# A change to a kernel

A Trainium2 kernel in raw Bass. Each change is traced through the code before it is run; then its result is given, and at the end why.

## The inputs

From the reference program:

~~~python
kernel_name = 'mk_pixart_resid_d1_seqx_r4_e6dc56'
~~~

The reference program's inputs, by name, type and shape:

~~~text
x: float32 [4, 512, 256]
cond_1024: float32 [4, 256]
ctx_1024: float32 [4, 512, 256]
mask_BxS_bf0: bool [4, 512]
mask_BxS2_bf0: bool [4, 512]
L0_xcond_n1_w: float32 [6, 512, 256]
L0_xcond_n1_b: float32 [6, 512]
L0_xcond_n2_w: float32 [6, 512, 256]
L0_xcond_n2_b: float32 [6, 512]
L0_xcond_n3_w: float32 [6, 512, 256]
L0_xcond_n3_b: float32 [6, 512]
L0_xcond_qkv_w: float32 [6, 768, 256]
L0_xcond_so_w: float32 [6, 256, 256]
L0_xcond_cq_w: float32 [6, 256, 256]
L0_xcond_ck_w: float32 [6, 256, 256]
L0_xcond_cv_w: float32 [6, 256, 256]
L0_xcond_co_w: float32 [6, 256, 256]
L0_xcond_f1_w: float32 [6, 1024, 256]
L0_xcond_f1_b: float32 [6, 1024]
L0_xcond_f2_w: float32 [6, 256, 1024]
L0_xcond_f2_b: float32 [6, 256]
L0_ffn_router_w: float32 [256, 8]
L0_ffn_router_b: float32 [8]
L0_ffn_w1: float32 [8, 256, 512]
L0_ffn_b1: float32 [8, 512]
L0_ffn_w2: float32 [8, 512, 256]
L0_ffn_b2: float32 [8, 256]
~~~

## The kernel

This version passes the check below. Parts that the changes do not touch are left out, as marked.

~~~python
from contextlib import ExitStack
import numpy as np
import concourse.bass as bass
from concourse import mybir
F32, BF16, U8, U32 = mybir.dt.float32, mybir.dt.bfloat16, mybir.dt.uint8, mybir.dt.uint32
ALU, ACT, AX = mybir.AluOpType, mybir.ActivationFunctionType, mybir.AxisListType.X
NL, D, H, DFF, HD = 6, 256, 16, 1024, 16
B, S = 4, 512
T = B * S
NE, FE, CAP = 8, 512, 640
P = 128
KD = D // P
TT = S // P
NT = T // P
CT = CAP // P
NJ = 2 * B
EPS = 1e-5
ROW = D + 4
PAD_DMAS = NE + 1
RING2 = 2
# ... lines 21 to 43 stand in the diff
K_PARTS = (0, 1, 0, 2, 1, 0)
NPROD = len(Q_PARTS)
HALF = 64
BLOCK = NPROD // 2 * HD
FIRST_ROWS = BLOCK + 1
# ... lines 49 to 56 stand in the diff
    def __init__(self):
        self.layer = 0
    def at(self, count, per_layer):
        return count + self.layer * per_layer
    def jobs(self, k, per_job):
        return self.at(k * per_job, NJ * per_job)
def is_cross(k):
    return k % NJ >= B
def head_of(g, i):
    return H // 2 * (i // 2) + 2 * g + i % 2
def first_rows(e):
    return HALF * e
def second_rows(e):
    return HALF * (1 - e)
def run_slots(eng, place, head0, slot):
    head0()
    slot(0, p2=False, p1=True, tail=False, head=True)
    slot(1, p2=True, p1=True, tail=False, head=True)
    with eng.Fori(0, NL - 1) as layer:
        place.layer = layer
        for k in range(2, 2 + NJ):
            slot(k, p2=True, p1=True, tail=True, head=True)
    place.layer = NL - 2
    for k in range(2 + NJ, 2 * NJ):
        slot(k, p2=True, p1=True, tail=True, head=k + 1 < 2 * NJ)
    slot(2 * NJ, p2=True, p1=False, tail=True, head=False)
    slot(2 * NJ + 1, p2=False, p1=False, tail=True, head=False)
def build(nc, a, out):
    with ExitStack() as top:
        sb = lambda name, shape, dt=F32: top.enter_context(nc.sbuf_tensor(name, shape, dt))
# ... lines 87 to 90 left out
        eps = sb("eps", [P, 1])
        maskrow = sb("maskrow", [2 * B, S], BF16)
        rows = nc.dram_tensor("expert_rows", (NE * CAP + 2 * T, ROW), F32, kind="Internal").ap()
        acc = nc.dram_tensor("token_sums", (T + CAP, D), F32, kind="Internal").ap()
        s_pad = top.enter_context(nc.semaphore("empty_rows_set"))
        with ExitStack() as attention:
            stack = lambda name: attention.enter_context(nc.sbuf_tensor(name, [P, H, S], BF16))
            qs = [stack(f"qstack{i}") for i in range(2)]
# ... lines 99 to 104 left out
def prepare(nc, a, x, mod, ident, identb, eps, maskrow, qs, ks, condT, nb):
    with ExitStack() as ctx:
        sb = lambda name, shape, dt=F32: ctx.enter_context(nc.sbuf_tensor(name, shape, dt))
        sem = lambda name: ctx.enter_context(nc.semaphore(name))
# ... lines 109 to 117 left out
        ps = ctx.enter_context(nc.psum_tensor("pps", [P, 2, 512], F32))
# ... lines 119 to 133 left out
        def _(sp):
            for i in range(NT // TT):
                tiles = slice(TT * i, TT * (i + 1))
                sp.dma_start(x[:, tiles, :], a["x"].rearrange("(t p) d -> p t d", p=P)[:, tiles, :]).then_inc(s_x[i], 16)
# ... lines 138 to 145 left out
        def _(pool):
# ... lines 147 to 149 left out
            pool.memset(eps[:, :], EPS).then_inc(s_const, 1)
# ... lines 151 to 156 left out
            for i in range(2):
                for e in range(2):
                    heads = slice(8 * e, 8 * e + 8)
                    first, second = first_rows(e) + 32, second_rows(e) + 32
                    pool.memset(pairs_of(qs[i][first:first + 32, heads, :]), TWO_ONES).then_inc(s_rows, 1)
                    pool.memset(pairs_of(qs[i][second:second + 32, heads, :]), 0.0).then_inc(s_rows, 1)
                    pool.memset(pairs_of(ks[i][first:first + 32, heads, :]), 0.0).then_inc(s_rows, 1)
                    pool.memset(pairs_of(ks[i][second:second + 32, heads, :]), TWO_ONES).then_inc(s_rows, 1)
# ... lines 165 to 180 left out
        def _(act):
# ... lines 182 to 184 left out
            nc.scalar.activation(lnv[:, :], mv[:, :, 1], ACT.Ln, bias=eps[:, 0:1]).then_inc(s_rs, 1)
# ... lines 186 to 188 left out
            nc.scalar.activation(gb[:, :], ps[:, 0, :], ACT.Copy).then_inc(s_gbc, 1)
        @blk.vector
        def _(dve):
# ... lines 192 to 207 left out
            nc.vector.tensor_scalar(ve[:, :], mv[:, :, 1], EPS, None, ALU.add).then_inc(s_rs, 1)
            dve.wait_ge(s_rs, 3)
            link(nc.vector.scalar_tensor_tensor(t1[:, :], y0[:, :], -0.5, y0[:, :], ALU.mult, ALU.mult))
            link(nc.vector.tensor_tensor(t1[:, :], t1[:, :], ve[:, :], ALU.mult))
            link(nc.vector.scalar_tensor_tensor(y0[:, :], t1[:, :], 1.5, y0[:, :], ALU.add, ALU.mult))
            for t in range(NT):
                ins = nc.vector.tensor_scalar(x[:, t, :], x[:, t, :], mv[:, t, 0:1], y0[:, t:t + 1],
                                              ALU.subtract, ALU.mult)
# ... lines 216 to 218 left out
            link(nc.vector.tensor_scalar(maskrow[:, :], mask8[:, :].bitcast(U8), MASKED, None, ALU.mult))
# ... lines 220 to 223 left out
def modulation(nc, mod, nb, bank, g, m):
    w = min(4, 3 * NL - 4 * g)
    src = bank[:, m * P:m * P + 32 * w].rearrange("p (j c) -> p j c", j=w)[:, :, 0:B]
    return nc.vector.scalar_tensor_tensor(mod[:, 4 * g:4 * g + w, m, :], src, 1.0 if m < 2 else 0.0,
                                          nb[:, 4 * g:4 * g + w, m:m + 1].to_broadcast([P, w, B]), ALU.add, ALU.add)
def layers(nc, a, x, mod, ident, identb, eps, maskrow, rows, acc, s_pad, qs, ks, condT, nb):
    with ExitStack() as ctx:
        sb = lambda name, shape, dt=F32: ctx.enter_context(nc.sbuf_tensor(name, shape, dt))
        sem = lambda name: ctx.enter_context(nc.semaphore(name))
# ... lines 233 to 238 left out
        parts = [sb(f"parts{w}", [P, 2, KD, S], BF16) for w in range(2)]
        low = sb("low", [P, KD, S], BF16)
        ropep = sb("ropep", [P, 4, S])
        rot = sb("rot", [P, KD, S])
        prob = sb("prob", [P, 8, S])
        v = [sb(f"v{b}", [P, TT, VROW]) for b in range(2)]
# ... lines 245 to 255 stand in the diff
        nw2 = [wide(wf1[:, :, :], 2), wide(wf2[:, :, :], 2)]
        nw4 = wcross[:, :, :, :].rearrange("p a k o -> p (a k o)").rearrange("p (i k o) -> p i k o", i=2, k=KD)
        norm_weights = {1: [nw1[:, i] for i in range(4)], 2: [nw2[i // 2][:, i % 2] for i in range(4)],
                        3: [nw2[i // 2][:, i % 2] for i in range(4)], 4: [nw4[:, i] for i in range(2)]}
        cos = sb("cos", [P, S])
        sin = sb("sin", [P, S])
        negmax = sb("negmax", [P, 2, TT, H // 2])
# ... lines 263 to 275 stand in the diff
        ps2 = psum("ps2", RING2)
        psv = psum("psv", 1)
        side = psum("side", 1)
# ... lines 279 to 286 left out
        s_mload = [sem(f"shift_loaded{i}") for i in range(2)]
        s_nw = [sem(f"norm_weights_loaded{g}") for g in range(5)]
        s_vones = sem("v_ones_set")
        s_p1full = sem("scores_ready")
        s_p1free = sem("scores_reduced")
        s_p2full = sem("shifted_ready")
# ... lines 293 to 298 stand in the diff
        s_var = sem("variance_ready")
        s_ln = sem("log_ready")
        s_guess = sem("rstd_guess_ready")
        s_xnat = sem("normed_ready")
        s_rot = sem("rope_done")
        s_hi = sem("high_part_ready")
        s_r1 = sem("high_residual_ready")
        s_mid = sem("mid_part_ready")
# ... lines 307 to 312 stand in the diff
        SECOND_DMAS = 16 * 4
        PART_DMAS = 16 * NPROD
# ... lines 315 to 330 stand in the diff
            tail, head = k >= 2, k + 1 < 2 * NJ
            places = places_of(k)
            plan = {i: [] for i in range(2 * SLOT_UNITS)}
            for g, (at, at_T) in NORM_WEIGHTS.get(k, {}).items():
                plan[at].append(("G", g))
                plan[at_T].append(("GT", g))
            if k == -1:
                plan[0] = [(w, c) for w in ("HT", "HQ", "HK") for c in range(2)]
                return plan
            def put(*names):
                for name in names:
# ... lines 342 to 348 stand in the diff
                put("HT", "HQ", "HK")
            if p2:
                plan[places["M"][1]].append(("M", 1))
            if p1:
                plan[places["M"][0]].append(("M", 0))
            if is_ffn(k):
                put("LT", "F1", "F2")
            return plan
        number, start = {}, {}
        for k in range(-1, 2 * NJ + 2):
# ... lines 359 to 362 left out
        assert start[2 + NJ] - start[2] == CHUNKS_PER_LAYER
        def wait_filled(eng, place, k, what, c):
            eng.wait_ge(s_full, place.at(number[(k, what, c)] + 1, CHUNKS_PER_LAYER))
        def wait_read(eng, place, k, what, c):
            eng.wait_ge(s_read, place.at(number[(k, what, c)] + 1, CHUNKS_PER_LAYER))
        def cross_before(j):
            return (j // NJ) * B + max(0, j % NJ - B) if j > 0 else 0
        def norm_index(k, what):
            return min(k + 1, 2 * NJ) + (what == "LT" and k + 1 < 2 * NJ) + cross_before(k - 2)
        def norms(place, k, what, add=0):
            return place.at(norm_index(k, what) + add, NJ + B)
        def norm_row(k, what):
            if what == "LT":
                j = k - 2
                return 3 * (j // NJ) + 2, j % B
            j = k + 1
            return 3 * (j // NJ) + (1 if is_cross(j) else 0), j % B
        @blk.sync
        def _(sp):
            place = Place()
            def at_layer(name, k):
                layer = place.layer + k // NJ
# ... lines 385 to 389 left out
            def load_cross_ffn(k):
                for i in range(4):
                    sp.dma_start(wcross[:, i, :, :], at_layer("wcross", k)[:, i].rearrange("l (k p) o -> p (l k) o", p=P)).then_inc(s_wcross, 16)
                sp.dma_start(wf1[:, :, :], at_layer("f1T", k).rearrange("l (k p) o -> p (l k) o", p=P)).then_inc(s_wffn, 16)
# ... lines 394 to 405 stand in the diff
                    for hf in range(2):
                        sp.wait_ge(s_first[hf], place.jobs(j, FIRST_DMAS))
                        sp.wait_ge(s_second[hf], place.jobs(j, SECOND_DMAS))
                sp.wait_ge((s_hi, s_mid, s_low)[part], place.jobs(j, 2) + w + 1)
# ... lines 410 to 413 left out
            def load_first(j, hf):
                if j >= 2:
                    sp.wait_ge(s_p2full, place.jobs(j - 2, 64) + 32 * (hf + 1))
                row = j % NJ
                for e in range(2):
                    at = first_rows(e)
                    heads = slice(8 * e + 4 * hf, 8 * e + 4 * hf + 4)
                    for w, stack in enumerate((qs, ks)):
                        sp.dma_start(stack[j % 2][at:at + BLOCK, heads, :],
                                     bounce[w][0:NPROD // 2].rearrange("r (c h) n -> (r c) h n", h=H)[:, heads, :]).then_inc(s_first[hf], 16)
                    sp.dma_start(ks[j % 2][at + BLOCK:at + BLOCK + 1, heads, :],
                                 maskrow[row:row + 1, None, :].to_broadcast([1, 4, S])).then_inc(s_first[hf], 16)
            def load_second(j, hf):
                for e in range(2):
                    at = second_rows(e)
                    heads = slice(8 * e + 4 * hf, 8 * e + 4 * hf + 4)
                    for w, stack in enumerate((qs, ks)):
                        sp.dma_start(stack[j % 2][at:at + BLOCK, heads, :],
                                     bounce[w][NPROD // 2:NPROD].rearrange("r (c h) n -> (r c) h n", h=H)[:, heads, :]).then_inc(s_second[hf], 16)
            def write_and_load(j):
# ... lines 434 to 438 left out
                for w in range(2):
                    sp.wait_ge(s_bounce[w], place.jobs(j + 1, PART_DMAS))
# ... lines 441 to 452 left out
            def slot(k, p2, p1, tail, head):
                side_done = place.at(start[k], CHUNKS_PER_LAYER)
                for g in NORM_WEIGHTS.get(k, {}):
# ... lines 456 to 461 stand in the diff
                if head and is_cross(k + 1):
                    wait_filled(sp, place, k, "HV", 1)
                    b = (k + 1) % B
                    sp.dma_start(ctxT[:, :, :], a["ctxT"].rearrange("(k p) n -> p k n", p=P)[:, :, b * S:(b + 1) * S]).then_inc(s_ctx, 16)
                if k % NJ == 6 and k < NJ:
# ... lines 467 to 477 stand in the diff
                e = k - NJ - 2
                if 0 <= e < NE:
                    sp.dma_start(rows[e * CAP:(e + 1) * CAP, :], a["empty"]).then_inc(s_pad, 16)
                if e == 0:
                    sp.dma_start(acc[T:T + CAP, :], a["empty"][:, 0:D]).then_inc(s_pad, 16)
            run_slots(sp, place, head0, slot)
# ... lines 484 to 489 stand in the diff
                if j or w:
                    pool.wait_ge(s_mid, done)
                    pool.wait_ge(s_low, done)
                nc.gpsimd.tensor_tensor(rot[:, 0, :], ropep[:, 0, :], ropep[:, 1, :], ALU.subtract).then_inc(s_rot, 1)
                nc.gpsimd.tensor_tensor(rot[:, 1, :], ropep[:, 2, :], ropep[:, 3, :], ALU.add).then_inc(s_rot, 1)
# ... lines 495 to 497 left out
                if w == 1:
                    pool.wait_ge(s_bounce[0], place.jobs(j + 1, PART_DMAS))
                elif j:
                    pool.wait_ge(s_bounce[1], place.jobs(j, PART_DMAS))
                nc.gpsimd.tensor_tensor(low[:, :, :], rot[:, :, :], parts[w][:, 1, :, :], ALU.subtract).then_inc(s_low, 1)
# ... lines 503 to 509 stand in the diff
                if tail and is_cross(k - 2):
                    j = k - 2
                    tiles = slice(TT * (j % B), TT * (j % B + 1))
                    pool.wait_ge(s_xnat, norms(place, k, "LT", 1))
# ... lines 514 to 519 stand in the diff
            place = Place()
            def begin(k, what, c):
                n = number[(k, what, c)]
                if n >= 1:
                    pe.wait_ge(s_read, place.at(n, CHUNKS_PER_LAYER))
                return side[:, 0, :]
            def transposes(bank, tiles):
                for i, tile in enumerate(tiles):
                    tr = nc.tensor.transpose(bank[:, i * P:(i + 1) * P], tile, ident[:, :])
                tr.then_inc(s_full, 1)
            def project_T(bank, w, act_T, m):
                for k in range(KD):
                    mm = nc.tensor.matmul(bank, w[:, k, m * P:(m + 1) * P], act_T[:, k, :], start=(k == 0), stop=(k == KD - 1))
                mm.then_inc(s_full, 1)
            def project(bank, w, act_T, t0, nk):
                for i in range(2):
                    t = t0 + i
                    for k in range(nk):
                        mm = nc.tensor.matmul(bank[:, i * D:(i + 1) * D], act_T[:, k, t * P:(t + 1) * P], w[:, k, :],
# ... lines 539 to 557 stand in the diff
                    if c == 0:
                        pe.wait_ge(s_xnat, norms(place, k, what, 1))
                    transposes(begin(k, what, c), [xnat[:, t, c * P:(c + 1) * P] for t in range(TT)])
                elif what in ("HQ", "HK", "HV"):
                    j = k if what == "HV" else k + 1
                    i = ("HQ", "HK", "HV").index(what)
                    if i == 0 and c == 0:
                        wait_read(pe, place, k, "HT", 0)
                        wait_read(pe, place, k, "HT", 1)
                        pe.wait_ge(s_wcross if is_cross(j) else s_wself, place.at(64 * (j // NJ + 1), 64))
# ... lines 568 to 571 left out
                    if i < 2:
                        project_T(begin(k, what, c), w, src, c)
                    else:
                        project(begin(k, what, c), w, src, 2 * c, KD)
                elif what == "G":
                    pe.wait_ge(s_nw[c], 16 * len(norm_weights[c]))
                    bank = begin(k, what, c)
                    for kk in range(KD):
                        for i in range(4):
                            weights = norm_weights[c][min(i, len(norm_weights[c]) - 1)]
                            mm = nc.tensor.matmul(bank[32 * i:32 * i + 32, :], condT[:, kk, :], weights[:, kk, :],
                                                  start=(kk == 0), stop=(kk == KD - 1))
                    mm.then_inc(s_full, 1)
                elif what == "GT":
                    wait_read(pe, place, k, "G", c)
                    transposes(begin(k, what, c), [gb[:, m * P:(m + 1) * P] for m in range(4)])
                elif what == "M":
                    j = k - 1 if c == 1 else k
                    pe.wait_ge(s_mpart, place.jobs(j, 2) + c + 1)
                    bank = begin(k, what, c)
                    for t in range(TT):
                        mm = nc.tensor.matmul(bank[0:16, t * P:(t + 1) * P], mpart[:, c, t, :, :, :].rearrange("p e a b -> p (e a b)"),
                                              identb[:, :], start=True, stop=True)
                    mm.then_inc(s_full, 1)
                elif what == "F1":
                    th, cc = divmod(c, 4)
                    if c == 0:
                        wait_read(pe, place, k, "LT", 0)
                        wait_read(pe, place, k, "LT", 1)
                        pe.wait_ge(s_wffn, place.at(64 * ((k - 2) // NJ + 1), 64))
                    bank = begin(k, what, c)
# ... lines 603 to 608 left out
                    mm.then_inc(s_full, 1)
                elif what == "F2":
# ... lines 611 to 613 left out
                    bank = begin(k, what, c)
                    for f in range(FT):
                        mm = nc.tensor.matmul(bank[:, 0:D], hT[th][:, f, t * P:(t + 1) * P], wf2[:, f, :], start=(f == 0), stop=(f == FT - 1))
                    mm.then_inc(s_full, 1)
            def pass2(j, u, i):
                g, kt = divmod(u, TT)
                q, kk = qs[j % 2], ks[j % 2]
                if u % 8 == 0 and i == 0:
                    pe.wait_ge(s_second[u // 8], place.jobs(j + 1, SECOND_DMAS))
                    pe.wait_ge(s_mload[u // 8], place.jobs(j + 1, 32))
                h, n = head_of(g, i), 4 * u + i
                if j > 0 or n >= RING2:
                    pe.wait_ge(s_prob, place.jobs(j, 64) + n - 1)
                nc.tensor.matmul(ps2[:, n % RING2, :], kk[0:ROWS, h, kt * P:(kt + 1) * P], q[0:ROWS, h, :],
                                 start=True, stop=True).then_inc(s_p2full, 1)
            def pv(j, u):
                g, kt = divmod(u, TT)
                if kt == 0 and (j > 0 or u > 0):
                    pe.wait_ge(s_os, place.jobs(j, 4) + g)
                pe.wait_ge(s_prob, place.jobs(j, 64) + 4 * u + 4)
# ... lines 634 to 638 left out
            def pass1(j, n):
                m, t = divmod(n, TT)
                if n % 16 == 0:
                    pe.wait_ge(s_first[n // 16], place.jobs(j + 1, FIRST_DMAS))
                if j > 0 or n >= 2:
                    pe.wait_ge(s_p1free, place.jobs(j, PAIRS) + n - 1)
                for e in range(2):
                    rows = slice(first_rows(e), first_rows(e) + FIRST_ROWS)
                    mm = nc.tensor.matmul(ps1[:, 2 * (n % 2) + e, :], qs[j % 2][rows, 8 * e + m, t * P:(t + 1) * P],
# ... lines 648 to 653 left out
            def slot(k, p2, p1, tail, head):
                plan = slot_chunks(k)
                for u in range(SLOT_UNITS):
                    if p2:
                        pass2(k - 1, u, 0)
                    if p1:
                        pass1(k, 2 * u)
                        pass1(k, 2 * u + 1)
                    if p2:
# ... lines 663 to 665 left out
                    if p2:
                        pass2(k - 1, u, 2)
                    if u and p2:
                        pv(k - 1, u - 1)
                    elif u == 0 and tail:
                        pv(k - 2, SLOT_UNITS - 1)
                    if p2:
# ... lines 673 to 677 left out
        def _(act):
            place = Place()
            act.preload_act_table_set(EXP_SET)
            def exp(j, u, i):
                n = 4 * u + i
                act.wait_ge(s_p2full, place.jobs(j, 64) + n + 1)
                if i == 0 and (j > 0 or u >= 2):
                    act.wait_ge(s_pv, place.jobs(j, 16) + u - 1)
# ... lines 686 to 693 stand in the diff
                act.wait_ge(s_var, norms(place, k, what, 1))
                nc.scalar.activation(lnv[:, :], mv[:, :, 1], ACT.Ln, bias=eps[:, 0:1]).then_inc(s_ln, 1)
                act.wait_ge(s_ln, norms(place, k, what, 1))
                nc.scalar.activation(y0[:, :], lnv[:, :], ACT.Exp, scale=-0.5).then_inc(s_guess, 1)
            def modulate(k, what, c):
# ... lines 699 to 708 left out
                nc.scalar.activation((nT if what == "LT" else xnT)[:, c, :], side[:, 0, :], ACT.Identity, scale=g, bias=be).then_inc(s_read, 1)
            def hi(j, w):
                act.wait_ge(s_rot, place.jobs(j, 4) + 2 * w + 2)
                if j > 0:
                    act.wait_ge(s_bounce[w], place.jobs(j, PART_DMAS))
                nc.scalar.activation(parts[w][:, 0, :, :], rot[:, :, :], ACT.Copy).then_inc(s_hi, 1)
            def mid(j, w):
                act.wait_ge(s_r1, place.jobs(j, 2) + w + 1)
                nc.scalar.activation(parts[w][:, 1, :, :], rot[:, :, :], ACT.Copy).then_inc(s_mid, 1)
            def gelu(k, th):
                wait_read(act, place, k, "F1", 4 * th + 3)
                nc.scalar.activation(hT[th][:, :, :], hT[th][:, :, :], ACT.Gelu).then_inc(s_gelu, 1)
                act.preload_act_table_set(EXP_SET)
            def side_work(k, what, c):
# ... lines 723 to 731 stand in the diff
                elif what == "HV":
                    wait_filled(act, place, k, what, c)
                    if k >= 2:
                        act.wait_ge(s_pv, place.jobs(k - 1, 16))
                    dst = v[k % 2][:, 2 * c:2 * c + 2, 0:H * (HD + 1)].rearrange("p t (h e) -> p t h e", h=H)[:, :, :, 0:HD]
                    nc.scalar.activation(dst, bank.rearrange("p (t h d) -> p t h d", t=2, h=H), ACT.Copy).then_inc(s_read, 1)
                elif what == "M":
                    j = k - 1 if c == 1 else k
                    wait_filled(act, place, k, what, c)
                    if j > 0:
                        act.wait_ge(s_mload[c], place.jobs(j, 32))
                    nc.scalar.activation(mrow[:, c, :], bank[0:16, :], ACT.Copy).then_inc(s_read, 1)
            def head0():
                rstd_guess(-1, "HT")
                for c in range(2):
                    modulate(-1, "HT", c)
# ... lines 748 to 751 left out
            def slot(k, p2, p1, tail, head):
                plan = slot_chunks(k)
                ffn = is_ffn(k)
                places = places_of(k)
                splits = places["SPLIT"]
                for at in range(2 * SLOT_UNITS):
                    u, half = divmod(at, 2)
                    if p2:
                        exp(k - 1, u, 2 * half)
                        exp(k - 1, u, 2 * half + 1)
                    if half == 1:
                        if u == 0 and tail:
                            copy_group(k, k - 2, TT - 1)
                        elif u and p2 and u % TT == 0:
# ... lines 766 to 768 left out
                    for of, what, steps in norm_steps(k):
                        if at == steps["guess"]:
                            rstd_guess(of, what)
                    if head and at in splits:
                        step, n = divmod(splits.index(at), 2)[::-1]
                        (hi, mid)[step](k + 1, n)
                    if ffn and at in places["GELU"]:
                        gelu(k, places["GELU"].index(at))
            run_slots(act, place, head0, slot)
        @blk.vector
        def _(dve):
            place = Place()
            steps = [0]
            def step(ins):
                steps[0] += 1
                ins.then_inc(s_dve, 1)
                return steps[0]
            def wait_step(n):
                dve.wait_ge(s_dve, place.at(n, DVE_PER_LAYER))
            def stats(k, what, t):
                j = k - 2 if what == "LT" else k + 1
# ... lines 790 to 797 stand in the diff
            def aggregate(what):
                wait_step(steps[0])
                nc.vector.memset(fence_at[:, :], 0.0)
                for t in range(TT):
                    n = step(nc.vector.bn_aggr(mv[:, t, :], st[:, t, :]))
                wait_step(n)
                nc.vector.tensor_scalar(ve[:, :], mv[:, :, 1], EPS, None, ALU.add).then_inc(s_var, 1)
            def normalise(k, what):
                j = k - 2 if what == "LT" else k + 1
                dve.wait_ge(s_guess, norms(place, k, what, 1))
                wait_step(step(nc.vector.scalar_tensor_tensor(lnv[:, :], y0[:, :], -0.5, y0[:, :], ALU.mult, ALU.mult)))
                wait_step(step(nc.vector.tensor_tensor(lnv[:, :], lnv[:, :], ve[:, :], ALU.mult)))
                wait_step(step(nc.vector.scalar_tensor_tensor(y0[:, :], lnv[:, :], 1.5, y0[:, :], ALU.add, ALU.mult)))
            def normed(k, what, t):
                j = k - 2 if what == "LT" else k + 1
                ins = nc.vector.tensor_scalar(xnat[:, t, :], x[:, TT * (j % B) + t, :], mv[:, t, 0:1], y0[:, t:t + 1],
                                              ALU.subtract, ALU.mult)
                if t == TT - 1:
                    ins.then_inc(s_xnat, 1)
            def maximum(j, n):
                m, t = divmod(n, TT)
                dve.wait_ge(s_p1full, place.jobs(j, PAIRS) + n + 1)
# ... lines 820 to 822 left out
            def shift_parts(j, hf):
                dve.wait_ge(s_p1free, place.jobs(j, PAIRS) + 16 * (hf + 1))
                by_side = lambda ap: ap[:, hf, :, :].rearrange("p t (e j) -> p t e j", e=2)
                wait_step(step(nc.vector.tensor_copy(mpart[:, hf, :, :, 0, :], by_side(negmax))))
# ... lines 827 to 842 stand in the diff
                            dve.wait_ge(s_table, 32)
                        else:
                            dve.wait_ge(s_rot, place.jobs(j, 4) + 2 * w)
                    first, second = (cos, sin) if c == 0 else (sin, cos)
                    nc.vector.tensor_tensor(ropep[:, c, :], bank, first[:, :], ALU.mult)
                    nc.vector.tensor_tensor(ropep[:, 2 + c, :], bank, second[:, :], ALU.mult).then_inc(s_read, 1)
                elif what == "GT":
                    for m in range(4):
                        ins = modulation(nc, mod, nb, bank, c, m)
                    ins.then_inc(s_read, 1)
                elif what == "F1":
                    th, cc = divmod(c, 4)
                    for i in range(2):
                        f = 2 * cc + i
                        ins = nc.vector.tensor_scalar(hT[th][:, f, :], bank[:, i * D:(i + 1) * D], f1b[:, f:f + 1], None, ALU.add)
                    ins.then_inc(s_read, 1)
                elif what == "F2":
# ... lines 860 to 863 left out
                    nc.vector.tensor_tensor(x[:, t, :], x[:, t, :], bank[:, 0:D], ALU.add).then_inc(s_read, 1)
                else:
                    j = k - 2
                    t0 = TT * (j % B) + 2 * c
                    nc.vector.tensor_tensor(x[:, t0:t0 + 2, :], x[:, t0:t0 + 2, :], bank.rearrange("p (t d) -> p t d", t=2),
                                            ALU.add).then_inc(s_read, 1)
            def head0():
                for t in range(TT):
                    stats(-1, "HT", t)
                aggregate("HT")
                normalise(-1, "HT")
                for t in range(TT):
                    normed(-1, "HT", t)
                for w, name in enumerate(("HQ", "HK")):
# ... lines 878 to 883 left out
                    nc.vector.tensor_tensor(rot[:, 1, :], ropep[:, 2, :], ropep[:, 3, :], ALU.add).then_inc(s_rot, 1)
# ... lines 885 to 890 left out
            def slot(k, p2, p1, tail, head):
                if k == 2:
                    steps_at_loop[0] = steps[0]
# ... lines 894 to 899 stand in the diff
                    if p1 and half == 0:
                        maximum(k, at)
                        if both:
# ... lines 903 to 912 stand in the diff
                                stats(of, what, t)
                        if at == norm["aggregate"]:
                            aggregate(what)
                        if at == norm["newton"]:
                            normalise(of, what)
                        for t in range(TT):
                            if at == norm["tiles"][t]:
                                normed(of, what, t)
                if p1:
                    shift_parts(k, 1)
            steps_at_loop = [0]
            run_slots(dve, place, head0, slot)
def experts(nc, a, x, ident, eps, out, rows, acc, s_pad):
    with ExitStack() as ctx:
        sb = lambda name, shape, dt=F32: ctx.enter_context(nc.sbuf_tensor(name, shape, dt))
        sem = lambda name: ctx.enter_context(nc.semaphore(name))
# ... lines 929 to 964 left out
        at = sb("at", [P, 2, NT])
# ... lines 966 to 968 left out
        ps = ctx.enter_context(nc.psum_tensor("eps8", [P, 8, 512], F32))
# ... lines 970 to 1002 left out
        PARTS = [(e, h) for e in range(NE) for h in range(2)]
        tiles_of = lambda h: range(3) if h == 0 else range(3, CT)
        @blk.sync
        def _(sp):
            x_tiles = a["x"].rearrange("(t p) d -> p t d", p=P)
            for i in range(NT // TT):
                tiles = slice(TT * i, TT * (i + 1))
                sp.dma_start(xin[:, tiles, :], x_tiles[:, tiles, :]).then_inc(s_xin[i], 16)
            sp.dma_start(rw[:, :, :], a["rw"].rearrange("(k p) e -> p k e", p=P)).then_inc(s_small, 16)
            sp.dma_start(rb[:, :], a["rb"].to_broadcast([P, NE])).then_inc(s_small, 16)
            sp.dma_start(token[:, :], a["token"]).then_inc(s_small, 16)
            sp.dma_start(b1[:, :, :], a["b1"]).then_inc(s_small, 16)
            sp.dma_start(b2[:, :, :].rearrange("p e d -> p (e d)"), a["b2"].to_broadcast([P, NE * D])).then_inc(s_small, 16)
# ... lines 1016 to 1020 left out
            for i in range(NT // TT):
                tiles = slice(TT * i, TT * (i + 1))
                sp.wait_ge(s_sum, i + 1)
                sp.dma_start(acc[0:T, :].rearrange("(t p) d -> p t d", p=P)[:, tiles, :], x[:, tiles, :]).then_inc(s_acc, 16)
# ... lines 1025 to 1041 left out
        def _(pool):
# ... lines 1043 to 1056 left out
            for e in range(NE):
                pool.wait_ge(s_xg[e % 3], 16 * (e // 3 + 1))
                for j in range(CT):
# ... lines 1060 to 1062 left out
                    pool.indirect_dma_start(acc, bass.IndirectOffsetOnAxis(xg[:, e % 3, j, D:D + 1].bitcast(U32), 0), yb[:, e % 2, j, :], None,
                                            compute_op=ALU.add).then_inc(s_add, 16)
        @blk.tensor
        def _(pe):
# ... lines 1067 to 1110 left out
            def outputs(n):
                e, h = PARTS[n]
                tiles = list(tiles_of(h))
                for i, j in enumerate(tiles):
                    m = 3 * e + j // 2 if h == 0 else 3 * e + 2
                    bank = ps[:, 6 + m % 2, :]
# ... lines 1117 to 1136 left out
        def _(act):
            act.preload_act_table_set(EXP_SET)
            act.wait_ge(s_var, 1)
            nc.scalar.activation(lnv[:, :], mv[:, :, 1], ACT.Ln, bias=eps[:, 0:1]).then_inc(s_ln, 1)
            act.wait_ge(s_ln, 1)
            nc.scalar.activation(y0[:, :], lnv[:, :], ACT.Exp, scale=-0.5).then_inc(s_guess, 1)
            for n in range(NT // TT * KD):
                tt, k = divmod(n, KD)
                act.wait_ge(s_zTf, n + 1)
                nc.scalar.activation(zT[:, k, tt * S:(tt + 1) * S], ps[:, n % 2, :], ACT.Copy).then_inc(s_zTr, 1)
# ... lines 1147 to 1156 left out
            def gated(n):
                e, h = PARTS[n]
                act.wait_ge(s_gate, e + 1)
                for j in tiles_of(h):
                    act.wait_ge(s_yr, 3 * e + j // 2 + 1 if h == 0 else 3 * e + 3)
                    nc.scalar.activation(yb[:, e % 2, j, :], yb[:, e % 2, j, :], ACT.Copy, scale=gate[:, e, j:j + 1]).then_inc(s_yg, 1)
# ... lines 1163 to 1168 left out
        def _(dve):
            steps = [0]
            def link(ins):
                steps[0] += 1
                ins.then_inc(s_d, 1)
                dve.wait_ge(s_d, steps[0])
# ... lines 1175 to 1181 left out
            for i in range(NT // TT):
                tiles = slice(TT * i, TT * (i + 1))
                dve.wait_ge(s_xin[i], 16)
                nc.vector.tensor_tensor(x[:, tiles, :], x[:, tiles, :], xin[:, tiles, :], ALU.add).then_inc(s_sum, 1)
# ... lines 1186 to 1188 left out
            nc.vector.tensor_scalar(ve[:, :], mv[:, :, 1], EPS, None, ALU.add).then_inc(s_var, 1)
# ... lines 1190 to 1194 left out
            for t in range(NT):
                nc.vector.tensor_scalar(zrow[:, t, 0:D], x[:, t, :], mv[:, t, 0:1], y0[:, t:t + 1],
                                        ALU.subtract, ALU.mult).then_inc(s_z, 1)
# ... lines 1198 to 1218 left out
            nc.vector.tensor_tensor(pickb[:, :, :], pick[:, 0, :, :], pick[:, 1, :, :], ALU.add).then_inc(s_pick, 1)
# ... lines 1220 to 1238 left out
            def gates(e):
# ... lines 1240 to 1245 left out
                nc.vector.tensor_tensor(gate[:, e, :], gate[:, e, :], first[:, e, :], ALU.add).then_inc(s_gate, 1)
# ... lines 1247 to 1254 left out
            def biased(n):
# ... lines 1256 to 1258 left out
                for first_tile, count in (((0, 2), (2, 1)) if h == 0 else ((3, 2),)):
                    m = 3 * e + (first_tile // 2 if h == 0 else 2)
                    dve.wait_ge(s_yf, m + 1)
                    nc.vector.tensor_tensor(yb[:, e % 2, first_tile:first_tile + count, :],
                                            ps[:, 6 + m % 2, 0:count * D].rearrange("p (t d) -> p t d", t=count),
                                            b2[:, e:e + 1, :].to_broadcast([P, count, D]), ALU.add).then_inc(s_yr, 1)
# ... lines 1265 to 1326 left out
~~~

## The check

Each version is built for the chip and then run in the instruction-level simulator with its race detector on. The run must end, and the outputs must be finite and agree with the reference within bounds. A version can fail by a data race, a semaphore race, a deadlock, NaN or inf, wrong values, a read of memory that it has not written, or a refusal by the build. The simulator fills memory that was never written with NaN and refuses most reads of bytes that still belong to an earlier tile.

## Change 1, to the kernel above

~~~diff
--- before.py
+++ after.py
@@ -21,23 +21,17 @@
 PAIRS = 32
 NORM_WEIGHTS = {0: {1: (18, 20), 2: (22, 24), 4: (26, 28)}, 1: {3: (25, 27)}}
 SHORT = {
-    "M": [23, 0], "HV": [1, 3], "T1": [2, 4, 6, 8], "HT": [5, 7], "HQ": [9, 11], "HK": [13, 15],
-    "T2": [16, 18], "O": [19, 21], "SPLIT": (13, 15, 19, 21),
-    "LN_NEXT": dict(stats=[22, 22, 23, 23], aggregate=24, guess=25, newton=26, tiles=[27, 27, 28, 28]),
-}
-SHORT_AFTER_LONG = {
-    "M": [24, 0], "HV": [1, 3], "T1": [2, 4, 6, 8], "HT": [7, 9], "HQ": [10, 12], "HK": [14, 16],
-    "T2": [17, 18], "O": [20, 21], "SPLIT": (14, 16, 20, 22),
-    "LN_HT": dict(stats=[0, 0, 0, 0], aggregate=1, guess=2, newton=3, tiles=[3, 4, 4, 5]),
-    "LN_NEXT": dict(stats=[22, 22, 23, 23], aggregate=24, guess=25, newton=26, tiles=[27, 27, 28, 28]),
+    "M": [25, 0], "HV": [1, 3], "HT": [6, 8], "HQ": [9, 11], "HK": [12, 14], "O": [18, 20],
+    "SPLIT": (14, 16, 19, 21), "PARTS": 23, "RECIP": 8, "NORM": (14, 15),
+    "LN_HT": dict(stats=[0, 0, 1, 1], aggregate=1, guess=2, newton=3, tiles=[3, 3, 4, 4]),
 }
 LONG = {
-    "M": [29, 0], "HV": [1, 3], "T1": [2, 4, 5, 6], "T2": [7, 8], "O": [9, 10], "HT": [11, 12], "HQ": [13, 14],
-    "HK": [15, 17], "LT": [16, 18], "F1": [19, 20, 21, 22, 23, 24, 25, 26], "F2": [27, 28, 30, 31],
-    "SPLIT": (16, 18, 20, 22), "GELU": (23, 27),
-    "LN_LT": dict(stats=[10, 10, 10, 10], aggregate=11, guess=12, newton=13, tiles=[13, 14, 14, 15]),
+    "M": [27, 0], "HV": [1, 3], "HT": [6, 8], "O": [11, 12], "HQ": [14, 15], "HK": [16, 18], "LT": [17, 19],
+    "F1": [20, 21, 22, 23, 24, 25, 26, 27], "F2": [28, 29, 30, 31],
+    "SPLIT": (17, 19, 21, 23), "GELU": (24, 28), "PARTS": 25, "RECIP": 5, "NORM": (9, 10),
+    "LN_HT": dict(stats=[0, 0, 1, 1], aggregate=1, guess=2, newton=3, tiles=[3, 3, 4, 4]),
+    "LN_LT": dict(stats=[12, 12, 12, 12], aggregate=13, guess=13, newton=14, tiles=[14, 14, 15, 15]),
 }
-LONG_AFTER_LONG = {**LONG, "LN_HT": dict(stats=[0, 0, 0, 0], aggregate=1, guess=2, newton=3, tiles=[3, 4, 4, 5])}
 SLOT_UNITS = 16
 MASKED = -3.0e38
 Q_PARTS = (0, 0, 1, 0, 1, 2)
@@ -49,8 +43,8 @@
 ROWS = HALF + BLOCK + 2
 VROW = H * (HD + 1) + HD
 FT = DFF // P
-CHUNKS_PER_LAYER = 200
-DVE_PER_LAYER = 196
+CHUNKS_PER_LAYER = 152
+DVE_PER_LAYER = 164
 TWO_ONES = 1.0 + 0x3F80 / 2 ** 23
 EXP_SET = "natural_log_exp_and_others"
 class Place:
@@ -245,11 +239,11 @@
         xnT = sb("xnT", [P, KD, S])
         ctxT = sb("ctxT", [P, KD, S])
         osum = sb("osum", [P, 4, S])
-        anat = sb("anat", [P, TT, D])
+        nT = sb("nT", [P, KD, S])
         hT = [sb(f"hT{th}", [P, FT, S // 2]) for th in range(2)]
         xnat = hT[1][:, 4:8, :]
         aT = hT[0][:, 0:4, :].rearrange("p (k a) n -> p k (a n)", k=KD)
-        nT = anat[:, :, :].rearrange("p (k a) n -> p k (a n)", k=KD)
+        recips = nT
         gb = hT[0][:, 4:6, :].rearrange("p a n -> p (a n)")
         wide = lambda ap, n: ap.rearrange("p a b -> p (a b)").rearrange("p (i k o) -> p i k o", i=n, k=KD)
         nw1 = wide(prob[:, :, :], 4)
@@ -263,13 +257,17 @@
         mres = sb("mres", [P, 2, TT, H // 2])
         mpart = sb("mpart", [P, 2, TT, 2, 2, H // 4], BF16)
         mrow = sb("mrow", [16, 2, S], BF16)
-        recip = sb("recip", [P, TT, H])
+        den = sb("den", [P, H * S // P])
+        recip = sb("recip", [P, H * S // P])
         st = sb("st", [P, TT, 6])
         mv = sb("mv", [P, TT, 2])
         lnv = sb("lnv", [P, TT])
         y0 = sb("y0", [P, TT])
         ve = sb("ve", [P, TT])
         fence_at = sb("fence_at", [P, 1])
+        pool_fence = sb("pool_fence", [P, 1])
+        sums = [nc.dram_tensor(f"value_sums{i}", (H, 32, S), F32, kind="Internal").ap() for i in range(2)]
+        inverse = [nc.dram_tensor(f"inverse{i}", (H, S), F32, kind="Internal").ap() for i in range(2)]
         bounce = [nc.dram_tensor(f"bounce{i}", (NPROD, D, S), BF16, kind="Internal").ap() for i in range(2)]
         psum = lambda name, n: ctx.enter_context(nc.psum_tensor(name, [P, n, 512], F32))
         ps1 = psum("ps1", 4)
@@ -293,6 +291,12 @@
         s_prob = sem("probs_ready")
         s_pv = sem("pv_unit_done")
         s_os = sem("pv_group_copied")
+        s_sums = sem("value_sums_written")
+        s_den = sem("probability_sums_loaded")
+        s_recip = sem("reciprocals_ready")
+        s_inv = sem("reciprocals_written")
+        s_aload = sem("attention_loaded")
+        s_anorm = sem("attention_normed")
         s_full = sem("chunk_filled")
         s_read = sem("chunk_read")
         s_gelu = sem("gelu_done")
@@ -307,6 +311,7 @@
         s_low = sem("low_part_ready")
         s_mpart = sem("shift_parts_ready")
         s_bias = sem("ffn_bias_added")
+        s_fence = sem("pool_waited")
         s_dve = sem("dve_step")
         blk = ctx.enter_context(nc.Block())
         FIRST_DMAS = 16 * 6
@@ -315,16 +320,13 @@
         def is_ffn(k):
             return k >= 2 and is_cross(k - 2)
         def places_of(k):
-            after_long = k < 2 or is_ffn(k - 1) or k == 2
-            return ((SHORT, SHORT_AFTER_LONG), (LONG, LONG_AFTER_LONG))[is_ffn(k)][after_long]
+            return LONG if is_ffn(k) else SHORT
         def norm_steps(k):
             steps, places = [], places_of(k)
-            if "LN_HT" in places and k + 1 < 2 * NJ:
+            if k + 1 < 2 * NJ:
                 steps.append((k, "HT", places["LN_HT"]))
             if "LN_LT" in places:
                 steps.append((k, "LT", places["LN_LT"]))
-            if "LN_NEXT" in places and "LN_HT" not in places_of(k + 1) and k + 2 < 2 * NJ:
-                steps.append((k + 1, "HT", places["LN_NEXT"]))
             return steps
         def slot_chunks(k):
             p2, p1 = 1 <= k <= 2 * NJ, k < 2 * NJ
@@ -342,7 +344,7 @@
                     for c, at in enumerate(places[name]):
                         plan[at].append((name, c))
             if tail:
-                put("T1", "T2", "O")
+                put("O")
             if p1:
                 put("HV")
             if head:
@@ -394,12 +396,9 @@
                 sp.dma_start(wf2[:, :, :], at_layer("f2T", k).rearrange("l (k p) o -> p (l k) o", p=P)).then_inc(s_wffn, 16)
                 sp.dma_start(f1b[:, :], at_layer("f1b", k).rearrange("l p f -> p (l f)")).then_inc(s_wffn, 16)
                 sp.dma_start(f2b[:, :], at_layer("f2b", k).to_broadcast([P, D])).then_inc(s_wffn, 16)
-            def shift_rows(k, j, hf):
-                wait_read(sp, place, k, "M", hf)
-                for e in range(2):
-                    at = second_rows(e) + BLOCK
-                    heads = slice(8 * e + 4 * hf, 8 * e + 4 * hf + 4)
-                    sp.dma_start(qs[j % 2][at:at + 2, heads, :], mrow[8 * e:8 * e + 8, hf, :]).then_inc(s_mload[hf], 16)
+            def write_sums(j, g):
+                sp.wait_ge(s_os, place.jobs(j, 4) + g + 1)
+                sp.dma_start(sums[j % 2][4 * g:4 * g + 4].rearrange("h r n -> (h r) n"), osum[:, g, :]).then_inc(s_sums, 16)
             def write_part(j, w, part):
                 order = (Q_PARTS, K_PARTS)[w]
                 if part == 0 and w == 0 and j > 0:
@@ -456,6 +455,8 @@
                     if k:
                         sp.wait_ge(s_full, start[k])
                     load_norm_weights(g)
+                if tail:
+                    write_sums(k - 2, 3)
                 if k % NJ == 2 and p1:
                     sp.wait_ge(s_full, side_done)
                     load_cross_ffn(k)
@@ -467,11 +468,12 @@
                     sp.wait_ge(s_full, side_done)
                     load_self(k + NJ)
                 if p2:
-                    shift_rows(k, k - 1, 1)
+                    write_sums(k - 1, 0)
                 if head:
                     write_and_load(k + 1)
-                if p1:
-                    shift_rows(k, k, 0)
+                if p2:
+                    write_sums(k - 1, 1)
+                    write_sums(k - 1, 2)
                 if head:
                     load_first(k + 1, 1)
                     load_second(k + 1, 1)
@@ -484,6 +486,7 @@
         @blk.gpsimd
         def _(pool):
             place = Place()
+            fences = [0]
             def split(k, j, w):
                 done = place.jobs(j, 2) + w
                 wait_read(pool, place, k, ("HQ", "HK")[w], 1)
@@ -503,7 +506,38 @@
             def head0():
                 for b in range(2):
                     pool.memset(v[b][:, :, :], 1.0).then_inc(s_vones, 1)
+            def shift_rows(k, j, hf):
+                wait_read(pool, place, k, "M", hf)
+                waited()
+                for e in range(2):
+                    at = second_rows(e) + BLOCK
+                    heads = slice(8 * e + 4 * hf, 8 * e + 4 * hf + 4)
+                    pool.dma_start(qs[j % 2][at:at + 2, heads, :], mrow[8 * e:8 * e + 8, hf, :]).then_inc(s_mload[hf], 16)
+            def waited():
+                if fences[0]:
+                    pool.wait_ge(s_fence, place.at(fences[0], 48))
+                fences[0] += 1
+                nc.gpsimd.tensor_tensor(pool_fence[:, :], eps[:, :], eps[:, :], ALU.add).then_inc(s_fence, 1)
+            def load_attention(k, j):
+                pool.wait_ge(s_sums, place.jobs(j + 1, 64))
+                waited()
+                pool.dma_start(den[:, :], sums[j % 2][:, HD].rearrange("h (c n) -> h c n", c=P // H)).then_inc(s_den, 16)
+                pool.wait_ge(s_full, place.at(start[k], CHUNKS_PER_LAYER))
+                waited()
+                for kk in range(KD):
+                    pool.dma_start(aT[:, kk, :], sums[j % 2][8 * kk:8 * kk + 8, 0:HD]).then_inc(s_aload, 16)
+                pool.wait_ge(s_recip, place.jobs(j + 1, 1))
+                waited()
+                pool.dma_start(inverse[j % 2].rearrange("h (c n) -> (h c) n", c=P // H), recip[:, :]).then_inc(s_inv, 16)
+                pool.wait_ge(s_inv, place.jobs(j + 1, 16))
+                waited()
+                for kk in range(KD):
+                    pool.dma_start(recips[:, kk, :], inverse[j % 2][8 * kk:8 * kk + 8, None, :].to_broadcast([8, HD, S])).then_inc(s_aload, 16)
             def slot(k, p2, p1, tail, head):
+                if p2:
+                    shift_rows(k, k - 1, 1)
+                if tail:
+                    load_attention(k, k - 2)
                 if head:
                     split(k, k + 1, 0)
                     split(k, k + 1, 1)
@@ -514,6 +548,8 @@
                     pool.wait_ge(s_wffn, place.at(64 * (j // NJ + 1), 64))
                     nc.gpsimd.tensor_tensor(x[:, tiles, :], x[:, tiles, :], f2b[:, None, :].to_broadcast([P, TT, D]),
                                             ALU.add).then_inc(s_bias, 1)
+                if p1:
+                    shift_rows(k, k, 0)
             run_slots(pool, place, head0, slot)
         @blk.tensor
         def _(pe):
@@ -539,19 +575,9 @@
                                               start=(k == 0), stop=(k == nk - 1))
                 mm.then_inc(s_full, 1)
             def side_work(k, what, c):
-                if what == "T1":
+                if what == "O":
                     if c == 0:
-                        pe.wait_ge(s_os, place.jobs(k - 1, 4))
-                    transposes(begin(k, what, c), [osum[:, g, c * P:(c + 1) * P] for g in range(4)])
-                elif what == "T2":
-                    if c == 0:
-                        wait_read(pe, place, k, "T1", 2)
-                        wait_read(pe, place, k, "T1", 3)
-                    transposes(begin(k, what, c), [anat[:, t, c * P:(c + 1) * P] for t in range(TT)])
-                elif what == "O":
-                    if c == 0:
-                        wait_read(pe, place, k, "T2", 0)
-                        wait_read(pe, place, k, "T2", 1)
+                        pe.wait_ge(s_anorm, place.jobs(k - 1, 2))
                     w = wcross if is_cross(k - 2) else wself
                     project(begin(k, what, c), w[:, 3], aT, 2 * c, KD)
                 elif what in ("HT", "LT"):
@@ -686,8 +712,8 @@
                 nc.scalar.activation(prob[:, 4 * (u % 2) + i, :], ps2[:, n % RING2, :], ACT.Exp,
                                      scale=HD ** -0.5).then_inc(s_prob, 1)
             def copy_group(k, j, g):
-                if g == 0 and k >= 2:
-                    wait_filled(act, place, k, "T1", 3)
+                if j > 0:
+                    act.wait_ge(s_sums, place.jobs(j - 1, 64) + 16 * (g + 1))
                 act.wait_ge(s_pv, place.jobs(j, 16) + 4 * g + 4)
                 nc.scalar.activation(osum[:, g, :], psv[:, 0, :], ACT.Copy).then_inc(s_os, 1)
             def rstd_guess(k, what):
@@ -723,9 +749,6 @@
                 bank = side[:, 0, :]
                 if what in ("HT", "LT"):
                     modulate(k, what, c)
-                elif what == "T2":
-                    wait_filled(act, place, k, what, c)
-                    nc.scalar.activation(aT[:, c, :], bank, ACT.Copy).then_inc(s_read, 1)
                 elif what == "G":
                     wait_filled(act, place, k, what, c)
                     nc.scalar.activation(gb[:, :], bank, ACT.Copy).then_inc(s_read, 1)
@@ -790,8 +813,6 @@
                 if t == 0:
                     if what == "LT":
                         wait_read(dve, place, k, "O", 1)
-                    elif "LN_HT" not in places_of(k):
-                        wait_read(dve, place, k - 1, "O", 1)
                     elif steps[0]:
                         wait_step(steps[0])
                 step(nc.vector.bn_stats(st[:, t, :], x[:, TT * (j % B) + t, :]))
@@ -827,16 +848,11 @@
                 wait_step(step(nc.vector.tensor_tensor(by_side(mres), by_side(negmax), mpart[:, hf, :, :, 0, :], ALU.subtract)))
                 nc.vector.tensor_copy(mpart[:, hf, :, :, 1, :], by_side(mres)).then_inc(s_mpart, 1)
             def side_work(k, what, c):
-                if what not in ("T1", "HQ", "HK", "O", "F1", "F2", "GT"):
+                if what not in ("HQ", "HK", "O", "F1", "F2", "GT"):
                     return
                 wait_filled(dve, place, k, what, c)
                 bank = side[:, 0, :]
-                if what == "T1":
-                    heads = bank.rearrange("p (h e) -> p h e", h=H)
-                    wait_step(step(nc.vector.reciprocal(recip[:, c, :], heads[:, :, HD])))
-                    nc.vector.tensor_tensor(anat[:, c, :].rearrange("p (h d) -> p h d", h=H), heads[:, :, 0:HD],
-                                            recip[:, c, :, None].to_broadcast([P, H, HD]), ALU.mult).then_inc(s_read, 1)
-                elif what in ("HQ", "HK"):
+                if what in ("HQ", "HK"):
                     j, w = k + 1, int(what == "HK")
                     if c == 0:
                         if j == 0 and w == 0:
@@ -894,6 +910,7 @@
                 if k == 2 + NJ:
                     assert steps[0] - steps_at_loop[0] == DVE_PER_LAYER, steps[0] - steps_at_loop[0]
                 plan = slot_chunks(k)
+                places = places_of(k)
                 for at in range(2 * SLOT_UNITS):
                     u, half = divmod(at, 2)
                     both = any(what in ("HQ", "HK", "O", "F1", "F2") for what, c in plan[2 * u])
@@ -903,10 +920,17 @@
                             maximum(k, at + 1)
                     if p1 and half == 1 and not both:
                         maximum(k, at)
-                    if p1 and at == 16:
-                        shift_parts(k, 0)
                     for what, c in plan[at]:
                         side_work(k, what, c)
+                    if p1 and at == places["PARTS"]:
+                        shift_parts(k, 0)
+                    if tail and at == places["RECIP"]:
+                        dve.wait_ge(s_den, place.jobs(k - 1, 16))
+                        nc.vector.reciprocal(recip[:, :], den[:, :]).then_inc(s_recip, 1)
+                    if tail and at in places["NORM"]:
+                        kk = places["NORM"].index(at)
+                        dve.wait_ge(s_aload, place.jobs(k - 1, 64))
+                        nc.vector.tensor_tensor(aT[:, kk, :], aT[:, kk, :], recips[:, kk, :], ALU.mult).then_inc(s_anorm, 1)
                     for of, what, norm in norm_steps(k):
                         for t in range(TT):
                             if at == norm["stats"][t]:
~~~

### Trace

1. The diff in order.
 - Place tables: T1/T2 go; PARTS, RECIP and NORM places are new, and O and LN_HT move. CHUNKS_PER_LAYER becomes 152, DVE_PER_LAYER 164.
 - Buffers: `anat` goes, `nT` is real with alias `recips`. `den`, `recip` [P,64], `pool_fence` and DRAM `sums`, `inverse` are new.
 - Semaphores: s_sums, s_den, s_recip, s_inv, s_aload, s_anorm and s_fence are new.
 - `places_of`, `norm_steps`, `slot_chunks`: LN_HT now runs in every slot with a head.
 - SP: `shift_rows` leaves; `write_sums` copies osum groups to DRAM.
 - Pool: `shift_rows`, `waited` and `load_attention` arrive.
 - PE: T1/T2 go; O waits on s_anorm.
 - ACT: `copy_group` waits on s_sums; T2 copies go.
 - DVE: T1 goes; a reciprocal and two multiplies arrive; `shift_parts(k, 0)` moves.

2. Do the counts agree? T1 had 4 chunks and T2 2 per slot, 48 per layer: 200-48=152. T1's reciprocal made 4 steps per slot, 32 per layer: 196-32=164. The fences per slot are two in shift_rows and four in load_attention, 6*8=48. Before the loop, slot 0 adds 1 and slot 1 adds 2, so the Python count is 3, then 51 after the body; with layer 4 the wait is 51+192=243, which is 3+5*48. All agree.

3. Is the head order kept? `sums` rows 4g+i come from osum group g, 32 rows each. T1 put group g at bank columns 128g, read as "p (h e)" with h=16, hence also index 4g+i. `aT[:, kk]` takes indices 8kk to 8kk+7 and 16 rows each: 128 partitions, as T2 gave. Row HD carries the denominator. `den` has partition h*8+c and 64 columns; `inverse` is written back with the same view. The broadcast to [8, HD, S] matches the partitions of aT. The values close.

4. Are aT and recips overwritten too soon? aT lies in hT[0][:,0:4], which F2 of slot k-1 reads; recips is nT, which F1 reads. Pool waits `s_full >= start[k]` before loading either, so all chunks of slot k-1 have been filled on PE. LT writes nT only after O, and O waits `s_anorm`, so both NORM multiplies have read recips. gb is hT[0][:,4:6], disjoint from aT. These close.

5. Is DRAM reuse ordered? Slot k writes sums[(k-1)%2], last read for job k-3 in slot k-1. O of slot k-1 waited s_anorm, which follows s_aload at 64, and s_recip after s_den. PE's pv for job k-1 in slot k comes later in PE order, and s_os follows it. `inverse` follows the same chain.

6. Does LN_HT see finished x? Self job b adds O in slot b+2; the cross job 4+b is normed in slot b+3. FFN of job j ends in slot j+2 and the next self job is normed in slot j+3. In LONG, O chunk 1 at 12 precedes the LT stats at 12. xnat for LT is written at 14; DVE has by then waited for O to be filled, after both HT chunks. These close.

7. Can the new waits form a cycle? DVE at RECIP 8 (SHORT) waits s_den, which needs the group 3 copy that ACT makes in u=0 and the SP write at the slot's start. Pool then waits s_recip and s_inv, loads recips and starts `split`, which needs HQ at 9 and 11. ACT's `hi` at 14 needs that split; no edge returns to RECIP. SP waits for copy 0 before write_and_load, and copy 0 depends on pv and old sums only. No cycle in the printed lines.

8. What identifies a completed `write_sums`? All four DMAs of all jobs increment one semaphore: `sp.dma_start(sums[j % 2][4 * g:4 * g + 4]...).then_inc(s_sums, 16)`. ACT waits `s_sums, place.jobs(j - 1, 64) + 16 * (g + 1)` before overwriting osum[:, g]. For j=1, g=0 the value is 16, meant to stand for DMA (0,0). Is DMA (0,1) held until (0,0) has landed? SP waits only s_os before each, and for j=0 copy_group has no s_sums wait at all. Thus (0,0) and (0,1) may be in flight together.

9. Does anything else make ACT know that (0,0) has landed? Slot 2 copies group 0 of job 1 at u=4, half 1. PE there needs `s_p1free` at 8 for pass1 n=9, which is maxima 0 to 7. DVE reaches RECIP only after the maximum at position 8, and RECIP is where s_den brings pool's full wait of 64. HT at 6 and 8 comes from x, not from attention. So the printed dependencies of copy 0 do not pass through pool's full wait. The 16 can be made up of increments of (0,0), (0,1), (0,2) and (0,3). The Trainium skill's DMA page says that one issuing engine's completions are not FIFO and asks for one semaphore per in-flight slot, since two DMAs on one semaphore can satisfy a wait early.

10. Is pool's total wait sound? `s_sums >= jobs(j + 1, 64)` wants 64 for job 0 in slot 2. SP issues (0,3) at that slot's start, then (1,0) after ACT's copy (1,0), which required only 16. So (1,0) may add its 16 while (0,3), or part of it, is outstanding; the total of 64 no longer names job 0's four DMAs. The den load could then read stale sums. SP never waits on s_sums itself, so nothing orders them.

11. Are the other DMA semaphores of the change alike? s_den has one DMA per job, and the next follows RECIP through Pool's wait on s_recip. s_inv has one per job with its own wait. s_aload counts four DMAs and is awaited only at 64, with the next job's loads behind O. s_mload is awaited at 32, and ACT holds the next mrow until then. Only s_sums is waited at intermediate values with unordered writers.

12. Legality: the DVE multiply and reciprocal use SBUF operands at partition 0, and pool issues plain DMAs and SBUF arithmetic. Space barely changes: anat's 4 KiB becomes nT's, plus about 256 bytes.

13. Forecast: values and counts hold and no cycle appears. The first fault met is ACT's partial wait on s_sums in slot 2, with pool's total wait open in the same way. The consequent overwrite of osum, or the stale read of sums, is the data side of the same fault. It is a missing order, not a certain wrong value in every timing; the race check should name the semaphore first, unless it treats one queue's DMAs as finishing in order.

Verdict before the run: it fails with a semaphore race (chance of passing: 32 in 100).

### Result

The version failed with a semaphore race.

~~~text
SemaphoreRace: SP (I-444) increments semaphore 142:value_sums_written from 64 to 80 and is not ordered after Pool (I-28642)'s wait for it >= 64, which can be met by SP (I-363) (incremented it to 32), SP (I-365) (incremented it to 48), SP (I-387) (incremented it to 64) and also by SP (I-365) (incremented it to 48), SP (I-387) (incremented it to 64) and this update: on hardware the wait may pass after either.
~~~

## Trying a fix

Step 10 found this fault. On `value_sums_written`, I-444 is the job-1, group-0 write, taking 64 to 80; I-363, I-365 and I-387 belong to job 0, group 3 being I-387. A semaphore per group must make each count name its writes, curing step 9's partial wait too.

~~~diff
--- before.py
+++ after.py
@@ -292,5 +292,5 @@
         s_pv = sem("pv_unit_done")
         s_os = sem("pv_group_copied")
-        s_sums = sem("value_sums_written")
+        s_sums = [sem(f"value_sums_written{g}") for g in range(4)]
         s_den = sem("probability_sums_loaded")
         s_recip = sem("reciprocals_ready")
@@ -399,5 +399,5 @@
             def write_sums(j, g):
                 sp.wait_ge(s_os, place.jobs(j, 4) + g + 1)
-                sp.dma_start(sums[j % 2][4 * g:4 * g + 4].rearrange("h r n -> (h r) n"), osum[:, g, :]).then_inc(s_sums, 16)
+                sp.dma_start(sums[j % 2][4 * g:4 * g + 4].rearrange("h r n -> (h r) n"), osum[:, g, :]).then_inc(s_sums[g], 16)
             def write_part(j, w, part):
                 order = (Q_PARTS, K_PARTS)[w]
@@ -520,5 +520,6 @@
                 nc.gpsimd.tensor_tensor(pool_fence[:, :], eps[:, :], eps[:, :], ALU.add).then_inc(s_fence, 1)
             def load_attention(k, j):
-                pool.wait_ge(s_sums, place.jobs(j + 1, 64))
+                for g in range(4):
+                    pool.wait_ge(s_sums[g], place.jobs(j + 1, 16))
                 waited()
                 pool.dma_start(den[:, :], sums[j % 2][:, HD].rearrange("h (c n) -> h c n", c=P // H)).then_inc(s_den, 16)
@@ -714,5 +715,5 @@
             def copy_group(k, j, g):
                 if j > 0:
-                    act.wait_ge(s_sums, place.jobs(j - 1, 64) + 16 * (g + 1))
+                    act.wait_ge(s_sums[g], place.jobs(j, 16))
                 act.wait_ge(s_pv, place.jobs(j, 16) + 4 * g + 4)
                 nc.scalar.activation(osum[:, g, :], psv[:, 0, :], ACT.Copy).then_inc(s_os, 1)
~~~

Each group's next write follows ACT's wait for the previous one, so it is ordered after every increment Pool counts. Where `j` is 0 in later layers, group 3 instead follows through `s_anorm`, O and `s_pv`. Three more semaphores are needed, and 142 is below the 256 on the core, of which some are reserved. No step or fence count changes. The waits add no new edge to a cycle; the main risk is a second fault that stopping at this race hid. Chance of passing: 77 in 100.

The patched version passed the check.

The pass confirms that the race is gone and that the fault it might have hidden does not show; the patched version was not run on a chip. The patch cures the fault with little extra order: ACT waits just for the earlier write of the same `osum` group, so it puts no order between writes of different groups of one job, at the price of three more semaphores. The number 142 in the forecast is one semaphore's number, not how many are in use. No other printed place needs mending.

## Why change 1 failed

The deciding rule: an increment that a wait does not count is safe when ordered after that wait, or after the increments counted. Job 1's first write was neither. The DMA skill page, cited in step 9, agrees; a chip could load `den` or `aT` from unlanded sums (not run). Before the change, T1 read `osum` in SBUF behind `s_os`, which ACT alone raises, so no DMA count stood between them.

The trace in hindsight. The forecast of a semaphore race was right, and step 10 decided it: "(1,0) may add its 16 while (0,3), or part of it, is outstanding". The run confirms that early increment against Pool's wait; the write that the message's second set leaves out is, in SP's order, (0,1) and not the (0,3) of step 10.

Step 13 is false in "The first fault met is ACT's partial wait on s_sums in slot 2": the message names Pool's wait. ACT's wait at 16 is the reason that the increment runs loose, but it is not reported itself.

Step 8 is false in "SP waits only s_os before each": between (0,0) and (0,1) SP runs `write_and_load(k + 1)`, which waits on `s_bounce`. Both sets in the message take the increment to 16, which in SP's order is (0,0), as already made. The run therefore does not bear out step 9's "The 16 can be made up of increments of (0,0), (0,1), (0,2) and (0,3)", nor the remark before the patch that step 9's partial wait needed a cure of its own. Steps 8 and 9 rest partly on left-out lines of `write_and_load` and of ACT's slot. The patched version has neither the partial ACT wait nor one count for several groups; writes of one group still share a semaphore, each ordered after the one before. Its pass leaves no deadlock or value fault standing in the simulator.

To carry over. When a change makes several DMAs of successive jobs raise one semaphore, check that each increment of the next job is ordered after every consumer's wait for the current total, or after the increments that make up that total; a producer gated only by a partial count gives neither order.
